# A change to a kernel

A Trainium2 kernel in raw Bass. Each change is traced through the code before it is run; then its result is given, and at the end why.

## The inputs

From the reference program:

~~~python
kernel_name = 'mk_gnn_preln_d2_gnn_r8_32da44'
~~~

The reference program's inputs, by name, type and shape:

~~~text
x: float32 [6250, 64]
src: int32 [200000]
dst: int32 [200000]
edge_attr_64: float32 [200000, 64]
L0_gnn_W: float32 [64, 64]
L0_gnn_b: float32 [64]
L1_gnn_msg_W1: float32 [192, 64]
L1_gnn_msg_b1: float32 [64]
L1_gnn_msg_W2: float32 [64, 64]
L1_gnn_msg_b2: float32 [64]
L1_gnn_upd_W1: float32 [128, 64]
L1_gnn_upd_b1: float32 [64]
L1_gnn_upd_W2: float32 [64, 64]
L1_gnn_upd_b2: float32 [64]
~~~

## The kernel

This version passes the check below. Parts that the changes do not touch are left out, as marked.

~~~python
import concourse.bass as bass
from concourse import mybir
from concourse.alu_op_type import AluOpType as ALU
from contextlib import ExitStack
def gnn_two_layers(nc: bass.Bass, x, src, dst, edge_x, l0_w, l0_b, msg_w1, msg_b1, msg_w2, msg_b2,
                   upd_w1, upd_b1, upd_w2, upd_b2, out):
    f32, i32, bf16, fp16 = mybir.dt.float32, mybir.dt.int32, mybir.dt.bfloat16, mybir.dt.float16
    ACT = mybir.ActivationFunctionType
    AX = mybir.AxisListType.X
    N, D = x.shape
    E = src.shape[0]
    P = 128
    NB = 50
    NP = NB * P
    NFULL, NREST = N // P, N % P
    T = 8
    SB = T * P
    NSB = -(-E // SB)
    U = 4
    NIT = NSB // U
    assert NSB % U == 0 and NP >= N + 64
    CH = -(-E // (P * P))
    COLS = CH * P
    W = 64
    PASSES = -(-N // W)
    HI = 50
    LN_EPS = 1e-5
    SLOTS = 8
    HS = -(-N // P)
    KEYS = HS * SLOTS
    BT = P // SLOTS
    NPART = 3
    BW = 2 * W
    MB, MS = 22, 16
    NMIX = 3
    MBR, MSR = 6, 4
    NCB = NMIX * MB + MBR
    S0 = NCB * BT // T
    assert S0 + NMIX * MS + MSR == NSB and MS % U == 0 and MSR % U == 0 and MB % 2 == 0 and MBR % 2 == 0
    ADDS = MB + MS
    OWN = 7
    OWN_AT = (3, 13)
    assert NMIX * len(OWN_AT) * OWN < NB <= (NMIX * len(OWN_AT) + 1) * OWN + OWN
    NCHUNK = -(-NB // T)
    QUAD_BANK = (0, 1, 6, 7)
    NWT = 15
    PT = 3
    PG = T - PT
    CAP = D
    BINS = 10
    BLK = 5
    BIN_NODES = BLK * P
    CHUNKS = BINS * CAP // P
    SLOTS_G = CHUNKS * P
    NPT = NSB * PT
    GE = PT * P
    ROUNDS = GE // CAP
    CENTRE = ROUNDS // 2 * SLOTS_G
    FAR = 8192.0
    MISSED = 1024.0
    SPLIT = 4 * P
    SPREAD_BANK = (5, 6)
    PICK_BANK = (7, 6, 5)
    PACK_BANK = 7
    NPICK = len(PICK_BANK)
    LEAD = 4
    NCODE = -(-NPT // P)
    RT = 42
    RG = RT // PT
    NR = NPT // RT
    MARK = 512.0
    assert BINS * BLK == NB and CHUNKS == 5 and GE < MARK and ROUNDS * SLOTS_G // 2 <= 2048
    assert NR * RT == NPT and NR % 2 == 0 and RT * BINS <= 512 and NSB % 2 == 0 and LEAD <= U
    src_dram = nc.dram_tensor("src_by_tile", (P, COLS), i32, kind="Internal").ap()
    g_dram = nc.dram_tensor("g_rows", (NP, D), f32, kind="Internal").ap()
    a_dram = nc.dram_tensor("a_rows", (NP, D), f32, kind="Internal").ap()
    b_dram = nc.dram_tensor("b_rows", (NP, D), f32, kind="Internal").ap()
    cnt_dram = nc.dram_tensor("count_by_node", (NB, P), f32, kind="Internal").ap()
    code_dram = nc.dram_tensor("slot_code", (NPT, P), fp16, kind="Internal").ap()
    def wide(ap, axis, n):
        shape = list(ap.shape)
        shape[axis] = n
        return ap.broadcast_to(shape)
    ctx = ExitStack()
    with ctx:
        def sb(name, shape, dt=f32):
            return ctx.enter_context(nc.sbuf_tensor(name, shape, dt))
        def sem(name):
            return ctx.enter_context(nc.semaphore(name))
# ... lines 90 to 138 left out
        X = sb("X", [P, NB, D])
        H = sb("H", [P, NB + 1, D])
        Y = sb("Y", [P, NB, D])
        Z = sb("Z", [P, NB, D])
# ... lines 143 to 160 left out
        wb = sb("wb", [P, U, D])
        eoT = sb("eoT", [P, 2, T, P])
# ... lines 163 to 175 left out
        chunk_cur = sb("chunk_cur", [P, 2, PT, CHUNKS], fp16)
# ... lines 177 to 209 left out
        rank_oh = y_flat[:, 0:o].bitcast(fp16).rearrange("p (a t s) -> p a t s", a=2, t=PT)
        slot_col = y_flat[:, o:o + CHUNKS].bitcast(fp16).rearrange("p (a c) -> p a c", a=2)
# ... lines 212 to 215 left out
        C_USED = -(-(o + CHUNKS * NPART * D) // (T * D))
# ... lines 217 to 222 left out
        psum = ctx.enter_context(nc.psum_tensor("psum", [P, 8, 512], f32))
# ... lines 224 to 286 left out
        acc_add = [sem(f"acc_add{l}") for l in range(3)]
# ... lines 288 to 322 left out
        packed_copied = sem("packed_copied")
        slot_src_done = sem("slot_src_done")
        slot_src_copied = sem("slot_src_copied")
        pick_ready = sem("pick_ready")
        picked = sem("picked")
        picked_copied = sem("picked_copied")
# ... lines 329 to 334 left out
        E_ROWS = E // P - (CH - 1) * P
        E_REST = E - (E // P) * P
        src_v, dst_v = (t[0:(CH - 1) * P * P].rearrange("(c q e) -> q c e", q=P, e=P) for t in (src, dst))
        TAIL = E // P * P
        def ahead(i, k, a):
            return i + (k + a) // U, (k + a) % U
        def at(i, k, a):
            j = k + a
            if isinstance(i, int):
                s = i * U + j
                return (s // U, s % U) if 0 <= s < NSB else None
            return i + j // U, j % U
        def opening(i, k):
            return isinstance(i, int) and i * U + k < 2
        def for_stages(eng, step):
            for k in range(-LEAD, 0):
                step(0, k)
            with eng.Fori(0, NIT - 1) as i:
                for k in range(U):
                    step(i, k)
            for k in range(U):
                step(NIT - 1, k)
        def for_superblocks(eng, step):
            with eng.Fori(0, NIT - 1) as i:
                for k in range(U):
                    step(i, k, False)
            for k in range(U):
                step(NIT - 1, k, True)
        def mixed_bodies(eng, step):
            for j in range(MB):
                step(0, j, body)
            with eng.Fori(1, NMIX) as i:
                for j in range(MB):
                    step(i, j, body)
            for j in range(MBR):
                step(NMIX, j, last_body)
        def gathered_at(j, steps, count):
            q = -(-j * count // steps)
            return q if -(-(j + 1) * count // steps) > q else None
        def order_of_adds(steps, count):
            at = [gathered_at(j, steps, count) for j in range(steps)]
            place_gathered, place_counted, n = [], [], 0
            for j in range(steps):
                if j and at[j - 1] is not None:
                    place_gathered.append(n)
                    n += 1
                place_counted.append(n)
                n += 1
            assert n == steps + count
            return at, place_gathered, place_counted
# ... lines 385 to 387 left out
        def _(sp):
            sp.wait_ge(s_pad, 1)
            for n, (view, t) in enumerate(((dst_v, dst), (src_v, src))):
# ... lines 391 to 397 left out
                if n == 0:
# ... lines 399 to 413 left out
                    for k in range(U):
                        sp.dma_start(wb[0:D, k, :], msg_w1[2 * D:3 * D, :]).then_inc(s_wc, 16)
            sp.wait_ge(s_srci, 1)
            sp.dma_start(src_dram, srci[:, :]).then_inc(s_srcd, 16)
# ... lines 418 to 442 left out
            def load_codes(r, s, k):
                sp.wait_ge(from_slot_ready, r * NSB + s + 1)
                sp.dma_start(code_row[:, k % 2, :].rearrange("p (t e) -> p t e", e=P),
                             wide(code_dram[bass.ds(s * PT, PT), :].rearrange("(a t) e -> a t e", a=1), 0, P)
                             ).then_inc(code_in[k % 2], 16)
            def load_indices(s, k):
                sp.dma_start(idx[:, k, 0:PG], src_dram[:, bass.ds(s * T, PG)]).then_inc(idx_in[1][k], 16)
            def load_edges(s, k, tiles=T, rest=None):
                if rest is None:
                    for half in range(2):
                        sp.dma_start(eo[:, k, half * 4:half * 4 + 4, 0:D],
                                     edge_x[bass.ds(s * SB + half * 4 * P, 4 * P), :].rearrange("(t p) d -> p t d", p=P)
                                     ).then_inc(e_in[k], 16)
                else:
                    sp.dma_start(eo[:, k, 0:tiles, 0:D],
                                 edge_x[s * SB:s * SB + tiles * P, :].rearrange("(t p) d -> p t d", p=P)).then_inc(e_in[k], 16)
                    sp.dma_start(eo[0:rest, k, tiles, 0:D], edge_x[s * SB + tiles * P:E, :]).then_inc(e_in[k], 16)
            def load_window(s, k):
                b0 = sp.value_load(base_i[0:1, bass.ds(s, 1)], min_val=0, max_val=NP - W)
                sp.dma_start(wb[D:2 * D, k, :], b_dram[bass.ds(b0, W), :]).then_inc(b_in[k], 16)
            def load_superblock(r, i, k, tiles=T, rest=None):
                s = i * U + k
                n = r * NSB + s
                if not (isinstance(i, int) and s + 1 >= NSB):
                    sp.wait_ge(added, n + 2)
                    load_indices(s + 1, (k + 1) % U)
                if not (isinstance(i, int) and s == 0):
                    sp.wait_ge(summed[1], n + 1)
                    load_edges(s, k, tiles, rest)
                load_window(s, k)
                load_codes(r, s, k)
# ... lines 474 to 515 left out
        def _(pool):
# ... lines 517 to 543 left out
            def link(ins):
                steps[0] += 1
                ins.then_inc(s_pool, 1)
                pool.wait_ge(s_pool, steps[0])
# ... lines 548 to 559 left out
            G = nc.gpsimd
# ... lines 561 to 591 left out
            def gather(ring, k, visit, table):
                pool.wait_ge(idx_in[ring][k], 16 * visit)
                pool.sem_inc(s_turn, 1)
                for t in range(PG if ring == 1 else T):
                    pool.indirect_dma_start(out=rows[:, k, t, :], out_offset=None, in_=table,
                                            in_offset=bass.IndirectOffsetOnAxis(ap=idx[:, k, t:t + 1], axis=0)
                                            ).then_inc(gathered[ring][k], 16)
            def gather_passes(ring, count, slots, used, table):
                pool.sem_inc(counts_reset[ring], 1)
                with pool.Fori(0, count) as r:
                    with pool.Fori(0, NIT) as i:
                        for k in slots:
                            gather(ring, k, r * NIT + i + 1, table)
                    pool.wait_ge(used, (r + 1) * NSB + U)
                    pool.sem_inc(s_turn, 1)
                    pool.inc_swdge_sem([gathered[ring][k] for k in slots],
                                       [16 * (PG if ring == 1 else T) * NIT for k in slots], mode="sub")
                    pool.sem_inc(counts_reset[ring], 1)
# ... lines 610 to 633 left out
        def _(dve):
            chain = [0]
            def link(ins):
                chain[0] += 1
                ins.then_inc(s_v, 1)
                dve.wait_ge(s_v, chain[0])
            V = nc.vector
# ... lines 641 to 661 left out
            def count_bad(t, ap, limit, op, valid=None):
                link(V.tensor_scalar(t, ap, limit, None, op))
                if valid is not None:
                    link(V.scalar_tensor_tensor(t, valid, 0.0, t, ALU.is_ge, ALU.mult))
                link(V.tensor_reduce(general[:, :], t, AX, ALU.add))
                link(V.tensor_tensor(bad[:, :], bad[:, :], general[:, :], ALU.add))
# ... lines 668 to 724 left out
            NBT = NSB * T // BT
# ... lines 726 to 781 left out
            def bc(t):
                return wide(t[:, :].rearrange("p (b d) -> p b d", d=1), 2, D)
            def layer_norm_relu(n):
                link(V.tensor_reduce(s1[:, :], X[:, :, :], AX, ALU.add))
                link(V.tensor_scalar(mean[:, :], s1[:, :], 1.0 / D, None, ALU.mult))
                link(V.tensor_tensor(Y[:, :, :], X[:, :, :], bc(mean), ALU.subtract))
                link(V.tensor_tensor(Z[:, :, :], Y[:, :, :], Y[:, :, :], ALU.mult))
                V.tensor_reduce(s2[:, :], Z[:, :, :], AX, ALU.add).then_inc(s_var[n], 1)
                dve.wait_ge(s_std[n], 1)
                link(V.reciprocal(rstd[:, :], std[:, :]))
                V.scalar_tensor_tensor(H[:, 1:NB + 1, :], Y[:, :, :], 0.0, bc(rstd), ALU.max, ALU.mult).then_inc(s_hready[n], 1)
            def edge_pass_setup(r, layer):
                link_r(V.tensor_scalar(pass_tmp[:, :], base_pass[:, :], general[:, :], None, ALU.mult))
                link_r(V.scalar_tensor_tensor(base[:, :], base_fast[:, :], fast[:, :], pass_tmp[:, :], ALU.mult, ALU.add))
                link_r(V.tensor_copy(base_i[:, :], base[0:1, :]))
                link_r(V.tensor_scalar(base_pass[:, :], base_pass[:, :], float(W), None, ALU.add))
                base3 = wide(base[:, :].rearrange("p (s t) -> p s t", t=1), 2, T)
                V.tensor_tensor(rel[:, :, :], dst3, base3, ALU.subtract).then_inc(s_pass[layer], 1)
                dve.wait_ge(s_pass[layer], r + 1)
                dve.sem_inc(s_turn, 1)
            s_setup = [None]
            def link_r(ins):
                n, r, s, per = s_setup[0]
                s_setup[0] = (n + 1, r, s, per)
                ins.then_inc(s, 1)
                dve.wait_ge(s, r * per + n + 1)
            def window_onehots(s, out_slot):
                return V.tensor_tensor(out_slot, wide(iota_w.rearrange("p (t c) -> p t c", t=1), 1, T),
                                       wide(rel2[:, bass.ds(s * T, T)].rearrange("p (t c) -> p t c", c=1), 2, W), ALU.is_equal)
# ... lines 811 to 836 left out
            def count_onehots(i, j, g):
                tile = i * MB * BT + j * BT + g * T
                dve.wait_ge(counted, tile + T)
                V.tensor_tensor(one_lo[:, g, :, :], digit[:, :, :],
                                wide(src_lo[:, bass.ds(tile, T)].rearrange("p (c t) -> p c t", c=1), 1, P), ALU.is_equal)
                for t in range(T):
                    V.tensor_scalar(keys[:, g * T + t, :], key_digit[:, :], key_of[:, bass.ds(tile + t, 1)], None,
                                    ALU.is_equal).then_inc(key_ready, 1)
            def slot_sums(i, j):
                V.tensor_scalar(slot_oh[:, j % 2, :], iota_bw[:, :], slot_node[:, bass.ds(i * MB + j - 2, 1)], None, ALU.is_equal)
                dve.wait_ge(multiplied, i * MB + j + 1)
                V.tensor_reduce(part[:, j % 2, :], psum[:, 4 + j % 2, 0:NPART * D].rearrange("p (k d) -> p d k", d=D), AX,
                                ALU.add).then_inc(part_ready, 1)
            def add_counted(i, j, b0, place_):
                dve.wait_ge(placed, i * MB + j - 1)
                dve.wait_ge(acc_add[0], i * ADDS + place_ + 1)
                V.tensor_tensor(acc[0:D, bass.ds(b0, BW)], acc[0:D, bass.ds(b0, BW)], psum[0:D, 6, 0:BW],
                                ALU.add).then_inc(acc_add[0], 1)
            def own_terms(chunk, step, after):
                blocks = slice(chunk * OWN, min(NB, chunk * OWN + OWN)) if isinstance(chunk, int) else bass.ds(chunk * OWN, OWN)
                n = blocks.stop - blocks.start if isinstance(chunk, int) else OWN
                if after is not None:
                    dve.wait_ge(s_own, after)
                if step < 2:
                    per = wide(dis[:, blocks].rearrange("p (b d) -> p b d", d=1), 2, D) if step == 0 else (
                        wide(b_l0[:, :].rearrange("p (b d) -> p b d", b=1), 1, n))
                    V.tensor_tensor(Y[:, blocks, :], Y[:, blocks, :], per, (ALU.mult, ALU.add)[step]).then_inc(s_own, 1)
                else:
                    held = H[:, 1:NB + 1, :]
                    V.tensor_tensor(X[:, blocks, :], X[:, blocks, :], held[:, blocks, :], ALU.add).then_inc(s_own, 1)
            def mixed_step(i, j, order):
# ... lines 868 to 889 left out
                if came is not None:
                    dve.wait_ge(summed[0], i * MS + came + U + 1)
                    dve.wait_ge(acc_add[0], i * ADDS + place_gathered[came] + 1)
                    V.tensor_tensor(acc[0:D, bass.ds(g0, W)], acc[0:D, bass.ds(g0, W)], psum[0:D, 7, 0:W],
                                    ALU.add).then_inc(acc_add[0], 1)
                if started:
                    add_counted(i, j, b0, place_counted[j])
                else:
                    dve.wait_ge(acc_add[0], place_counted[j] + 1)
                    dve.sem_inc(acc_add[0], 1)
            dve.wait_ge(s_acc0, 2)
# ... lines 901 to 904 left out
            for j in range(2):
                b0 = dve.value_load(base_i[0:1, (NCB + j - 2) * 2:(NCB + j - 2) * 2 + 1], min_val=0, max_val=NP - BW)
                slot_sums(NMIX, MBR + j)
                add_counted(NMIX, MBR + j, b0, MBR + MSR + j)
            dve.wait_ge(acc_add[0], NMIX * ADDS + MBR + MSR + 3)
            def all_gathered_passes():
                with dve.Fori(0, passes) as r:
                    s_setup[0] = (0, r, s_pdone[2], 4)
                    edge_pass_setup(r, 2)
                    def onehots_of(i, k):
                        dve.wait_ge(summed[2], r * NSB + i * U + k + 1)
                        window_onehots(i * U + k, onehot0[:, k]).then_inc(onehot[2], 1)
                    def step(i, k, last):
                        n = r * NSB + i * U + k
                        b0 = dve.value_load(base_i[0:1, bass.ds(i * U + k, 1)], min_val=0, max_val=NP - W)
                        if not last or k + 3 < U:
                            onehots_of(*ahead(i, k, 3))
                        dve.wait_ge(acc_add[2], n + 2)
                        dve.wait_ge(summed[2], n + U + 1)
                        V.tensor_tensor(acc[0:D, bass.ds(b0, W)], acc[0:D, bass.ds(b0, W)], psum[0:D, 6 + k % 2, 0:W],
                                        ALU.add).then_inc(acc_add[2], 1)
                    for k in range(3):
                        onehots_of(0, k)
                    for_superblocks(dve, step)
                dve.wait_ge(acc_add[2], passes * NSB + 2)
                dve.sem_inc(s_turn, 1)
            def message_pass_setup(done):
# ... lines 932 to 948 left out
                rel_pe = rel[:, :, PG:T]
                V.tensor_tensor(rel_pe, rel_pe, pe_far.rearrange("p (s t) -> p s t", t=PT), ALU.add).then_inc(s_pass[1], 1)
            def message_passes():
                with dve.Fori(0, passes1) as r:
                    def onehots_of(i, k):
                        dve.wait_ge(summed[1], r * NSB + i * U + k + 1)
                        window_onehots(i * U + k, eo[:, k, :, D:2 * D]).then_inc(onehot[1], 1)
                    def ranks_of(i, k):
                        s = i * U + k
                        V.tensor_tensor(rank_oh[:, k % 2, :, :], wide(digit16[:, 0:P].rearrange("p (t c) -> p t c", t=1), 1, PT),
                                        wide(pe_slot[:, bass.ds(s * PT, PT)].rearrange("p (t c) -> p t c", c=1), 2, P),
                                        ALU.is_equal).then_inc(ranked, 1)
                    def copy_packed(i, k):
                        dve.wait_ge(packed, r * NSB + i * U + k + 1)
                        V.tensor_copy(slot_col[:, k % 2, :], psum[:, PACK_BANK, 0:CHUNKS]).then_inc(packed_copied, 1)
                    def picks(i, k):
                        n = r * NSB + i * U + k
                        if not opening(i, k):
                            dve.wait_ge(picked, NPICK * (n - 1))
                        dve.wait_ge(slot_src_copied, 2 * n + 2)
                        for h in range(BLK):
                            ins = V.tensor_scalar(pick[:, k % 2, h, :], slot_src[:, k % 2, :], node_cmp[:, h:h + 1], None,
                                                  ALU.is_equal)
                        ins.then_inc(pick_ready, 1)
                    def slots_to_edges(i, k):
                        n = r * NSB + i * U + k
                        dve.wait_ge(code_in[k % 2], 16 * code_visit(i, k))
                        if not opening(i, k):
                            dve.wait_ge(returned, n - 1)
                        for c in range(CHUNKS):
                            ins = V.tensor_scalar(from_slot[:, k % 2, c, :], code_row[:, k % 2, :], slot_cmp[:, c:c + 1], None,
                                                  ALU.is_equal)
                        ins.then_inc(from_slot_ready, 1)
                    def code_visit(i, k):
                        return r * (NSB // 2) + i * (U // 2) + k // 2 + 1
                    def add_rows(i, k):
                        n = r * NSB + i * U + k
                        dve.wait_ge(gathered[1][k], 16 * PG * (i + 1))
                        dve.wait_ge(returned, n + 1)
                        V.tensor_tensor(msg[:, k % 2, 0:PG, :], psum[:, 2 + k % 2, 0:PG * D].rearrange("p (t d) -> p t d", d=D),
                                        rows[:, k, 0:PG, :], ALU.add).then_inc(added, 1)
                    def add_sums(i, k):
                        n = r * NSB + i * U + k
                        b0 = dve.value_load(base_i[0:1, bass.ds(i * U + k, 1)], min_val=0, max_val=NP - W)
                        dve.wait_ge(acc_add[1], n + 1)
                        dve.wait_ge(summed[1], n + U + 1)
                        V.tensor_tensor(acc[:, bass.ds(b0, W)], acc[:, bass.ds(b0, W)], psum[:, 4, 0:W],
                                        ALU.add).then_inc(acc_add[1], 1)
                    def step(i, k):
                        if isinstance(i, int) and i == 0 and k == -2:
                            dve.wait_ge(s_bd, 16 * NCHUNK)
                        if isinstance(i, int) and i == 0 and k == -1:
                            dve.wait_ge(counts_reset[1], r + 1)
                            dve.sem_inc(s_turn, 1)
                        for work_, ahead_ in ((onehots_of, 3), (ranks_of, 4), (add_rows, 1), (slots_to_edges, 2), (picks, 3),
                                              (copy_packed, 4), (add_sums, 0)):
                            to = at(i, k, ahead_)
                            if to is not None:
                                work_(*to)
                    for_stages(dve, step)
                    s_setup[0] = (0, r, s_pdone[1], 12)
                    message_pass_setup(link_r)
                    dve.wait_ge(s_pass[1], r + 2)
                    dve.sem_inc(s_turn, 1)
                dve.wait_ge(acc_add[1], passes1 * NSB + 1)
                dve.sem_inc(s_turn, 1)
            with dve.If(passes > 1):
                all_gathered_passes()
# ... lines 1017 to 1024 left out
            def chunk(c):
                return slice(c * T, min(NB, c * T + T))
            def per_node(t, c):
                m = chunk(c).stop - chunk(c).start
                return wide(t[:, chunk(c)].rearrange("p (b d) -> p b d", d=1), 2, D)
            def scale_sums(c):
                dve.wait_ge(s_stT, c + 1)
                for b in range(chunk(c).start, chunk(c).stop):
                    ins = V.scalar_tensor_tensor(Z[:, b, :], psum[:, c % 4, (b % T) * D:(b % T + 1) * D], dis[:, b:b + 1],
                                                 Y[:, b, :], ALU.mult, ALU.add)
                ins.then_inc(s_gelu_in, 1)
            def centre(c):
                cols = chunk(c)
                dve.wait_ge(s_gelu, c + 1)
                link(V.tensor_tensor(X[:, cols, :], X[:, cols, :], Z[:, cols, :], ALU.add))
                link(V.tensor_reduce(s1[:, cols], X[:, cols, :], AX, ALU.add))
                V.scalar_tensor_tensor(Y[:, cols, :], per_node(s1, c), -1.0 / D, X[:, cols, :], ALU.mult, ALU.add
                                       ).then_inc(s_centred, 1)
            def variance(c):
                cols = chunk(c)
                dve.wait_ge(s_square, c + 1)
                V.tensor_reduce(s2[:, cols], Z[:, cols, :], AX, ALU.add).then_inc(s_var[1], 1)
# ... lines 1047 to 1053 left out
            rel_pe = rel[:, :, PG:T]
            V.tensor_tensor(rel_pe, rel_pe, pe_far.rearrange("p (s t) -> p s t", t=PT), ALU.add).then_inc(s_pass[1], 1)
            dve.wait_ge(s_std[1], 1)
            dve.wait_ge(s_centred, NCHUNK)
            link(V.reciprocal(rstd[:, :], std[:, :]))
            def normalise(c):
                cols = chunk(c)
                V.scalar_tensor_tensor(H[:, cols.start + 1:cols.stop + 1, :], Y[:, cols, :], 0.0, per_node(rstd, c), ALU.max, ALU.mult
                                       ).then_inc(s_hready[1], 1)
            def target_rows(c):
                cols = chunk(c)
                m = cols.stop - cols.start
                dve.wait_ge(s_ac, c + 1)
                j = 2 + 2 * (c % 2)
                ps3 = psum[:, j:j + 2, :].rearrange("p a (b d) -> p (a b) d", d=2 * D)[:, 0:m, :]
                b1 = wide(b_msg1[:, :].rearrange("p (b d) -> p b d", b=1), 1, m)
                V.tensor_tensor(Z[:, cols, :], ps3[:, :, D:2 * D], b1, ALU.add).then_inc(s_bc, 1)
            def split_rows(c, part_no):
                cols = chunk(c)
                dve.wait_ge(s_hi if part_no == 1 else s_mid, c + 1)
                of = Y[:, cols, :] if part_no == 1 else split_rest[:, cols, :]
                ins = V.tensor_tensor(split_rest[:, cols, :], of, atab[:, cols, part_no - 1, :], ALU.subtract)
                if part_no == 1:
                    ins.then_inc(s_split_v, 1)
                else:
                    link(ins)
                    V.tensor_copy(atab[:, cols, 2, :], split_rest[:, cols, :]).then_inc(s_tab3, 1)
# ... lines 1081 to 1103 left out
        def _(act):
            act.wait_ge(s_const, 12)
            def sqrt_var(n):
                act.wait_ge(s_var[n], 1)
                nc.scalar.activation(std[:, :], s2[:, :], ACT.Sqrt, bias=eps_t[:, :], scale=1.0 / D).then_inc(s_std[n], 1)
# ... lines 1109 to 1112 left out
            for half in (slice(0, D), slice(D, 2 * D)):
                nc.scalar.activation(w_msg2T[:, half], psum[0:D, 7, 0:D], ACT.Copy).then_inc(s_wTc, 1)
            act.wait_ge(s_wT, 2)
            for half in (slice(0, D), slice(D, 2 * D)):
                nc.scalar.activation(w_agg[:, half], psum[:, 7, 128:128 + D], ACT.Copy).then_inc(s_wTc, 1)
                nc.scalar.activation(w_node[0:1, half], psum[0:1, 7, 256:256 + D], ACT.Copy).then_inc(s_wTc, 1)
            nc.scalar.activation(w_out[:, :], w_upd2[:, :], ACT.Copy, scale=0.5).then_inc(s_wTc, 1)
            act.wait_ge(s_codeT, 1)
# ... lines 1121 to 1125 left out
            def evacuate(i, j, order):
                act.wait_ge(multiplied, i * MB + j + 1)
                for t in range(BT):
                    act.wait_ge(counted, i * MB * BT + j * BT + t + 1 + BT)
                    nc.scalar.activation(counts[:, j % 2, :, t * SLOTS:(t + 1) * SLOTS],
                                         psum[:, t % 4, 0:KEYS].rearrange("p (h m) -> p h m", m=SLOTS), ACT.Copy
                                         ).then_inc(evacuated, 1)
            mixed_bodies(act, evacuate)
            def chunk(c):
                return slice(c * T, min(NB, c * T + T))
# ... lines 1136 to 1144 left out
            def copy_quad(q):
                act.wait_ge(s_quad, q + 1)
                m = min(4, NB - q * 4)
                nc.scalar.activation(hT[D:2 * D, q * 4 * P:(q * 4 + m) * P], psum[D:2 * D, QUAD_BANK[q % 4], 0:m * P], ACT.Copy
                                     ).then_inc(s_quadc, 1)
            def middle_part(c):
                act.wait_ge(s_split_v, c + 1)
                nc.scalar.activation(atab[:, chunk(c), 1, :], split_rest[:, chunk(c), :], ACT.Copy).then_inc(s_mid, 1)
            NQUAD = -(-NB // 4)
# ... lines 1154 to 1171 left out
            with act.Fori(0, passes1) as r:
                def hold_chunks(i, k):
                    n = r * NSB + i * U + k
                    if not opening(i, k):
                        act.wait_ge(packed, n - 1)
                    nc.scalar.activation(chunk_cur[:, k % 2, :, :], chunk_src[:, bass.ds((i * U + k) * PT, PT), :], ACT.Copy
                                         ).then_inc(chunk_held, 1)
                def copy_transposed(i, k):
                    n = r * NSB + i * U + k
                    if not opening(i, k):
                        act.wait_ge(returned, n - 1)
                    for h in range(2):
                        act.wait_ge(transposed, 2 * n + h + 1)
                        nc.scalar.activation(eoT[:, k % 2, h * 4:h * 4 + 4, :],
                                             psum[:, h, :].rearrange("p (t e) -> p t e", e=P), ACT.Copy).then_inc(eoT_ready, 1)
                def copy_slot_src(i, k):
                    n = r * NSB + i * U + k
                    if not opening(i, k):
                        act.wait_ge(pick_ready, n - 1)
                    for part_no, cols in enumerate((slice(0, SPLIT), slice(SPLIT, SLOTS_G))):
                        act.wait_ge(slot_src_done, 2 * n + part_no + 1)
                        nc.scalar.activation(slot_src[:, k % 2, cols], psum[:, SPREAD_BANK[part_no], 0:cols.stop - cols.start],
                                             ACT.Copy).then_inc(slot_src_copied, 1)
                def relu(i, k):
                    n = r * NSB + i * U + k
                    act.wait_ge(added, n + 1 + U)
                    nc.scalar.activation(msg[:, k % 2, 0:PG, :], msg[:, k % 2, 0:PG, :], ACT.Relu).then_inc(relu_done, 1)
                    nc.scalar.activation(msg[:, k % 2, PG:T, :],
                                         psum[:, 2 + k % 2, PG * D:T * D].rearrange("p (t d) -> p t d", d=D), ACT.Relu
                                         ).then_inc(relu_done, 1)
                def copy_picked(i, k):
                    n = r * NSB + i * U + k
                    if not opening(i, k):
                        act.wait_ge(returned, n - 1)
                    for u in range(NPICK):
                        m = min(2, CHUNKS - 2 * u)
                        act.wait_ge(picked, NPICK * n + u + 1)
                        nc.scalar.activation(picked_rows[:, k % 2, 2 * u:2 * u + m, :],
                                             psum[:, PICK_BANK[u], 0:m * NPART * D].rearrange("p (c d) -> p c d", c=m), ACT.Copy
                                             ).then_inc(picked_copied, 1)
                def step(i, k):
                    for work_, ahead_ in ((hold_chunks, 4), (copy_transposed, 2), (copy_slot_src, 3), (relu, 1), (copy_picked, 2)):
                        to = at(i, k, ahead_)
                        if to is not None:
                            work_(*to)
                for_stages(act, step)
            act.wait_ge(s_wt, NWT * 16)
            for c in range(0, NP, 512):
                m = min(512, NP - c)
                q = c // 512
                act.wait_ge(s_u2, q + 1)
                nc.scalar.activation(acc[:, c:c + m], psum[:, q % 4, 0:m], ACT.Relu, bias=b_upd1[:, :]).then_inc(s_u2c, 1)
        @block.tensor
        def _(pe):
            TT = nc.tensor
            pe.wait_ge(s_const, 12)
            def index_transposes(n):
                pe.wait_ge(s_rawf, n + 1)
                for c in range(CH):
                    ins = TT.transpose(psum[:, c // 4, (c % 4) * P:(c % 4 + 1) * P], rawf[:, c, :], ident[:, :])
                    if c % 4 == 3 or c == CH - 1:
                        ins.then_inc(s_tabT, 1)
# ... lines 1234 to 1238 left out
            ins.then_inc(s_tile0, 1)
            TT.matmul(psum[:, 5, 0:NSB], first_row[:, :], dstf[:, 0:NSB * T:T], start=True, stop=True).then_inc(s_tile0, 1)
            for q in range(T):
                ins = TT.matmul(psum[:, 5, 256 + q * CH:256 + (q + 1) * CH], expand[:, q, :], rawf[:, :, 0], start=True, stop=True)
            ins.then_inc(s_slots, 1)
            index_transposes(1)
            pe.wait_ge(s_bad, 1)
            TT.matmul(psum[:, 6, 0:1], ones[:, :], bad[:, :], start=True, stop=True).then_inc(s_badp, 1)
            pe.wait_ge(s_mode, 1)
            passes = pe.value_load(passes_i[0:1, 0:1], min_val=1, max_val=PASSES)
            NHALF = NSB * T // BT // 2
            for half in range(2):
                pe.wait_ge(s_edgeslot, half + 1)
                for b in range(NHALF):
                    col = 128 + half * NHALF + b
# ... lines 1254 to 1261 left out
            with pe.If(passes > 1):
# ... lines 1263 to 1270 left out
                TT.matmul(psum[:, 4, 0:HI], zeros[:, :], zeros[:, 0:HI], start=False, stop=True)
            TT.matmul(psum[:, 7, 0:1], ones[:, :], bad[:, :], start=True, stop=True).then_inc(s_hist, 1)
            pe.wait_ge(s_dis, 1)
            TT.transpose(psum[0:NB, 7, 0:P], cnt[:, :], ident[:, :]).then_inc(s_hist, 1)
# ... lines 1275 to 1312 left out
            TT.matmul(psum[:, 7, 128:128 + D], w_msg2T[:, :], w_upd1[:, :], start=True, stop=True)
            TT.matmul(psum[0:1, 7, 256:256 + D], b_msg2[:, :], w_upd1[:, :], start=True, stop=True).then_inc(s_wT, 1)
            pe.wait_ge(s_wTc, 7)
            pe.wait_ge(s_code, 1)
            TT.matmul(psum[:, 4, 0:1], ones[:, :], far_max[:, :], start=True, stop=True).then_inc(s_crowd, 1)
            for q in range(NCODE):
                m = min(P, NPT - q * P)
# ... lines 1320 to 1327 left out
            def multiply(i, j, q, of):
                if q == 0:
                    pe.wait_ge(evacuated, (i * MB + j) * BT + 4)
                    pe.wait_ge(part_ready, i * MB + j)
                for h in range(q * HS // of, (q + 1) * HS // of):
                    ins = TT.matmul(psum[:, 4 + (j + 1) % 2, 0:NPART * D], counts[:, (j + 1) % 2, h, :],
                                    gtab[:, h, :, :].rearrange("p k d -> p (k d)"), start=(h == 0), stop=(h == HS - 1))
                if q == of - 1:
                    ins.then_inc(multiplied, 1)
            def place(i, j, added_by):
                pe.wait_ge(part_ready, i * MB + j + 1)
                if not isinstance(i, int) or i * MB + j >= 3:
                    pe.wait_ge(acc_add[0], i * ADDS + added_by)
                TT.matmul(psum[0:D, 6, 0:BW], part[:, j % 2, :], slot_oh[:, j % 2, :], start=True, stop=True).then_inc(placed, 1)
            def sum_gathered(i, k, place_gathered):
                pe.wait_ge(onehot[0], i * MS + k + 1)
                pe.wait_ge(gathered[0][k % U], 16 * T * (i * (MS // U) + k // U + 1))
                if k >= 1:
                    pe.wait_ge(acc_add[0], i * ADDS + place_gathered[k - 1] + 2)
                elif not (isinstance(i, int) and i == 0):
                    pe.wait_ge(acc_add[0], i * ADDS + (body[1][MS - 1] + 2 - ADDS))
                for t in range(T):
                    ins = TT.matmul(psum[0:D, 7, 0:W], rows[:, k % U, t, :], onehot0[:, k % U, t, :],
                                    start=(t == 0), stop=(t == T - 1))
                ins.then_inc(summed[0], 1)
            def mixed_step(i, j, order):
                at, place_gathered, place_counted = order
                first = isinstance(i, int) and i * MB + j
                for t in range(BT):
# ... lines 1357 to 1359 left out
                    TT.matmul(psum[:, t % 4, 0:KEYS], one_lo[:, t // T, :, t % T], keys[:, t, :],
                              start=True, stop=True).then_inc(counted, 1)
                    if t >= 2 and (not isinstance(i, int) or first >= 1):
                        multiply(i, j, t - 2, BT - 2)
# ... lines 1364 to 1371 left out
            with pe.If(passes > 1):
                pe.sem_inc(summed[2], U)
                pe.sem_inc(acc_add[2], 2)
                with pe.Fori(0, passes) as r:
                    pe.wait_ge(counts_reset[2], r + 1)
                    pe.sem_inc(s_turn, 1)
                    with pe.Fori(0, NIT) as i:
                        for k in range(U):
                            n = r * NSB + i * U + k
                            pe.wait_ge(onehot[2], n + 1)
                            pe.wait_ge(gathered[2][k], 16 * T * (i + 1))
                            pe.wait_ge(acc_add[2], n + 1)
                            for t in range(T):
                                ins = TT.matmul(psum[0:D, 6 + k % 2, 0:W], rows[:, k, t, :], onehot0[:, k, t, :],
# ... lines 1386 to 1395 left out
            NQUAD = -(-NB // 4)
            def transpose_quad(q):
                if q == 0:
                    pe.wait_ge(s_gelu_in, NCHUNK)
                if q >= 4:
                    pe.wait_ge(s_quadc, q - 3)
                pe.wait_ge(s_hready[1], q // 2 + 1)
                for b in range(4 * q, min(NB, 4 * q + 4)):
                    ins = TT.transpose(psum[:, QUAD_BANK[q % 4], (b % 4) * P:(b % 4 + 1) * P],
                                       H[:, b:b + 2, :].rearrange("p b d -> p (b d)"), ident[:, :])
                ins.then_inc(s_quad, 1)
            def source_and_target_rows(c):
                pe.wait_ge(s_quadc, min(NQUAD, 2 * c + 2))
                if c >= 2:
                    pe.wait_ge(s_ac, c - 1)
                    pe.wait_ge(s_bc, c - 1)
                for b in range(c * T, min(NB, c * T + T)):
                    j = 2 + 2 * (c % 2) + (b % T) // 4
                    ins = TT.matmul(psum[:, j, (b % 4) * 2 * D:(b % 4 + 1) * 2 * D], hT[:, b * P:(b + 1) * P], w_ab[:, :],
                                    start=True, stop=True)
                ins.then_inc(s_ab, 1)
# ... lines 1417 to 1432 left out
            passes1 = pe.value_load(passes1_i[0:1, 0:1], min_val=1, max_val=PASSES * ROUNDS)
            with pe.Fori(0, passes1) as r:
                def transpose_edges(i, k):
                    n = r * NSB + i * U + k
                    pe.wait_ge(onehot[1], n + 1)
                    pe.wait_ge(e_in[k], 32 * (r * NIT + i + 1))
                    for h in range(2):
                        if not (isinstance(i, int) and i * U + k == 0):
                            pe.wait_ge(eoT_ready, 2 * n - 1 + h)
                        for t in range(h * 4, h * 4 + 4):
                            ins = TT.transpose(psum[:, h, (t % 4) * P:(t % 4 + 1) * P], eo[:, k, t, :], ident[:, :])
                        ins.then_inc(transposed, 1)
                def edge_and_target_terms(k, t, alone):
                    for half in (0, D):
                        ins = TT.matmul(psum[half:half + D, 2 + k % 2, t * D:(t + 1) * D], eoT[:, k % 2, t, half:half + D],
                                        wb[:, k, :], start=True, stop=alone)
                    return ins
                def gathered_tiles(i, k):
                    n = r * NSB + i * U + k
                    pe.wait_ge(b_in[k], 16 * (r * NIT + i + 1))
                    for t in range(PG):
                        if t % 4 == 0:
                            pe.wait_ge(eoT_ready, 2 * n + t // 4 + 1)
                        edge_and_target_terms(k, t, True)
                def picked_tiles(i, k):
                    n = r * NSB + i * U + k
                    pe.wait_ge(from_slot_ready, n + 3)
                    pe.wait_ge(picked_copied, NPICK * (n + 1))
                    for t in range(PT):
                        edge_and_target_terms(k, PG + t, False)
                        to = psum[:, 2 + k % 2, (PG + t) * D:(PG + t + 1) * D]
                        for c in range(CHUNKS):
                            for h in range(NPART):
                                ins = TT.matmul(to, from_slot[:, k % 2, c, t * P:(t + 1) * P],
                                                picked_rows[:, k % 2, c, h * D:(h + 1) * D],
                                                start=False, stop=(c == CHUNKS - 1 and h == NPART - 1))
                    ins.then_inc(returned, 1)
                def sum_messages(i, k):
                    n = r * NSB + i * U + k
                    pe.wait_ge(relu_done, 2 * n + 2)
                    pe.wait_ge(acc_add[1], n + 1)
                    for t in range(T):
                        half = (t % 2) * D
                        ins = TT.matmul(psum[half:half + D, 4, 0:W], msg[:, k % 2, t, :], eo[:, k, t, D:2 * D],
                                        start=(t < 2), stop=(t >= T - 2))
                    ins.then_inc(summed[1], 1)
                def pack_slots(i, k):
                    n = r * NSB + i * U + k
                    pe.wait_ge(ranked, n + 1)
                    pe.wait_ge(chunk_held, n + 1)
                    if not opening(i, k):
                        pe.wait_ge(picked_copied, NPICK * (n - 2) + 1)
                    for t in range(PT):
                        ins = TT.matmul(psum[:, PACK_BANK, 0:CHUNKS], rank_oh[:, k % 2, t, :], chunk_cur[:, k % 2, t, :],
                                        start=(t == 0), stop=(t == PT - 1))
                    ins.then_inc(packed, 1)
                def spread_slot_src(i, k):
                    n = r * NSB + i * U + k
                    pe.wait_ge(packed_copied, n + 1)
                    if not opening(i, k):
                        pe.wait_ge(picked_copied, NPICK * (n - 1))
                    elif k == 1:
                        pe.wait_ge(slot_src_copied, 2 * n)
                    for part_no, chunks in enumerate((range(0, SPLIT // P), range(SPLIT // P, CHUNKS))):
                        for c in chunks:
                            ins = TT.matmul(psum[:, SPREAD_BANK[part_no], (c - chunks[0]) * P:(c - chunks[0] + 1) * P],
                                            wide(slot_col[:, k % 2, c:c + 1], 1, P), ident16[:, :], start=True, stop=True)
                        ins.then_inc(slot_src_done, 1)
                def pick_rows(i, k):
                    n = r * NSB + i * U + k
                    pe.wait_ge(pick_ready, n + 1)
                    for u in range(NPICK):
                        if u == 0:
                            pe.wait_ge(packed_copied, n + (2 if later(i, k, 1) else 1))
                        elif u == 1:
                            pe.wait_ge(slot_src_copied, 2 * n + (4 if later(i, k, 1) else 2))
                        for c in range(2 * u, min(2 * u + 2, CHUNKS)):
                            for h in range(BLK):
                                for half in range(2):
                                    ins = TT.matmul(psum[half * CAP:(half + 1) * CAP, PICK_BANK[u],
                                                         (c % 2) * NPART * D:(c % 2 + 1) * NPART * D],
                                                    pick[:, k % 2, h, c * P + half * CAP:c * P + (half + 1) * CAP],
                                                    atab[:, (2 * c + half) * BLK + h, :, :].rearrange("p k d -> p (k d)"),
                                                    start=(h == 0), stop=(h == BLK - 1))
                        ins.then_inc(picked, 1)
                def later(i, k, a):
                    return at(i, k, a) is not None
                def step(i, k):
                    for work_, ahead_ in ((gathered_tiles, 1), (picked_tiles, 1), (transpose_edges, 2), (spread_slot_src, 3),
                                          (pick_rows, 2), (pack_slots, 4), (sum_messages, 0)):
                        to = at(i, k, ahead_)
                        if to is not None:
                            work_(*to)
                pe.wait_ge(s_tab3, NCHUNK)
                for_stages(pe, step)
            pe.wait_ge(acc_add[1], passes1 * NSB + 1)
            pe.wait_ge(s_cntr, 16)
            HB = 512 // P
            def hidden(c):
                m = min(512, NP - c)
                q = c // 512
                if q >= 4:
                    pe.wait_ge(s_u2c, q - 3)
                TT.matmul(psum[:, q % 4, 0:m], w_node[:, :], hT[:, c:c + m], start=True, stop=False)
                TT.matmul(psum[:, q % 4, 0:m], w_agg[:, :], acc[:, c:c + m], start=False, stop=True).then_inc(s_u2, 1)
            def output(b):
                c = b // T
                if b % T == 0 and c >= 2:
                    pe.wait_ge(s_u3c, c - 1)
                if b % HB == 0:
                    pe.wait_ge(s_u2c, b // HB + 1)
                ins = TT.matmul(psum[:, 4 + c % 2, (b % T) * D:(b % T + 1) * D], acc[:, b * P:(b + 1) * P], w_out[:, :],
                                start=True, stop=True)
                if b % T == T - 1 or b == NB - 1:
                    ins.then_inc(s_u3, 1)
# ... lines 1548 to 1554 left out
_INS = ['x', 'src', 'dst', 'edge_attr_64', 'L0_gnn_W', 'L0_gnn_b', 'L1_gnn_msg_W1', 'L1_gnn_msg_b1', 'L1_gnn_msg_W2',
        'L1_gnn_msg_b2', 'L1_gnn_upd_W1', 'L1_gnn_upd_b1', 'L1_gnn_upd_W2', 'L1_gnn_upd_b2']
def kernel(**inputs):
# ... lines 1558 to 1563 left out
    for name in _INS:
        a = _np.ascontiguousarray(inputs[name])
        arrays[f"in_{name}_dram"] = a
        args.append(nc.dram_tensor(f"in_{name}_dram", a.shape, _mybir.dt.from_np(a.dtype), kind="ExternalInput").ap())
    args.append(nc.dram_tensor("out_0_dram", inputs['x'].shape, _mybir.dt.float32, kind="ExternalOutput").ap())
# ... lines 1569 to 1572 left out
~~~

## The check

Each version is built for the chip and then run in the instruction-level simulator with its race detector on. The run must end, and the outputs must be finite and agree with the reference within bounds. A version can fail by a data race, a semaphore race, a deadlock, NaN or inf, wrong values, a read of memory that it has not written, or a refusal by the build. The simulator fills memory that was never written with NaN and refuses most reads of bytes that still belong to an earlier tile. The race detector takes semaphore waits and drains, with what follows from them, as order. Queue order serves between TensorE's matmuls and transposes, except in the row-tile case below; on another engine it does not order a compute instruction's write after an earlier compute instruction's read, whatever the distance. It also counts as data races, when nothing orders them, two engines on one PSUM bank and 32-partition quadrant, reads included; two matmuls from different row tiles of one tiling mode into one bank and quadrant; and two Pool instructions in which different Q7 cores both read or both write the same 16 partitions, the cores being counted from each operand's start partition. A wait on an engine's compute instruction covers its earlier compute instructions. Most reads of SBUF or PSUM bytes last written under another tensor's name are refused, padding included.

## Change 1, to the kernel above

~~~diff
--- before.py
+++ after.py
@@ -61,7 +61,8 @@
     SPLIT = 4 * P
     SPREAD_BANK = (5, 6)
     PICK_BANK = (7, 6, 5)
-    PACK_BANK = 7
+    PACK_BANK = 4
+    PACK_COLS = slice(W, W + CHUNKS)
     NPICK = len(PICK_BANK)
     LEAD = 4
     NCODE = -(-NPT // P)
@@ -960,7 +961,7 @@
                                         ALU.is_equal).then_inc(ranked, 1)
                     def copy_packed(i, k):
                         dve.wait_ge(packed, r * NSB + i * U + k + 1)
-                        V.tensor_copy(slot_col[:, k % 2, :], psum[:, PACK_BANK, 0:CHUNKS]).then_inc(packed_copied, 1)
+                        V.tensor_copy(slot_col[:, k % 2, :], psum[:, PACK_BANK, PACK_COLS]).then_inc(packed_copied, 1)
                     def picks(i, k):
                         n = r * NSB + i * U + k
                         if not opening(i, k):
@@ -1000,8 +1001,8 @@
                         if isinstance(i, int) and i == 0 and k == -1:
                             dve.wait_ge(counts_reset[1], r + 1)
                             dve.sem_inc(s_turn, 1)
-                        for work_, ahead_ in ((onehots_of, 3), (ranks_of, 4), (add_rows, 1), (slots_to_edges, 2), (picks, 3),
-                                              (copy_packed, 4), (add_sums, 0)):
+                        for work_, ahead_ in ((add_rows, 0), (ranks_of, 4), (onehots_of, 3), (copy_packed, 4), (picks, 3),
+                                              (slots_to_edges, 2), (add_sums, 0)):
                             to = at(i, k, ahead_)
                             if to is not None:
                                 work_(*to)
@@ -1210,7 +1211,7 @@
                                              psum[:, PICK_BANK[u], 0:m * NPART * D].rearrange("p (c d) -> p c d", c=m), ACT.Copy
                                              ).then_inc(picked_copied, 1)
                 def step(i, k):
-                    for work_, ahead_ in ((hold_chunks, 4), (copy_transposed, 2), (copy_slot_src, 3), (relu, 1), (copy_picked, 2)):
+                    for work_, ahead_ in ((hold_chunks, 4), (copy_slot_src, 3), (relu, 0), (copy_transposed, 2), (copy_picked, 2)):
                         to = at(i, k, ahead_)
                         if to is not None:
                             work_(*to)
@@ -1442,35 +1443,33 @@
                         for t in range(h * 4, h * 4 + 4):
                             ins = TT.transpose(psum[:, h, (t % 4) * P:(t % 4 + 1) * P], eo[:, k, t, :], ident[:, :])
                         ins.then_inc(transposed, 1)
-                def edge_and_target_terms(k, t, alone):
-                    for half in (0, D):
-                        ins = TT.matmul(psum[half:half + D, 2 + k % 2, t * D:(t + 1) * D], eoT[:, k % 2, t, half:half + D],
-                                        wb[:, k, :], start=True, stop=alone)
-                    return ins
-                def gathered_tiles(i, k):
+                def edge_and_target_terms(i, k):
                     n = r * NSB + i * U + k
                     pe.wait_ge(b_in[k], 16 * (r * NIT + i + 1))
-                    for t in range(PG):
+                    for t in range(T):
                         if t % 4 == 0:
                             pe.wait_ge(eoT_ready, 2 * n + t // 4 + 1)
-                        edge_and_target_terms(k, t, True)
-                def picked_tiles(i, k):
+                        for half in (0, D):
+                            TT.matmul(psum[half:half + D, 2 + k % 2, t * D:(t + 1) * D], eoT[:, k % 2, t, half:half + D],
+                                      wb[:, k, :], start=(t == 0), stop=False)
+                def return_rows(i, k):
                     n = r * NSB + i * U + k
                     pe.wait_ge(from_slot_ready, n + 3)
                     pe.wait_ge(picked_copied, NPICK * (n + 1))
                     for t in range(PT):
-                        edge_and_target_terms(k, PG + t, False)
                         to = psum[:, 2 + k % 2, (PG + t) * D:(PG + t + 1) * D]
                         for c in range(CHUNKS):
                             for h in range(NPART):
                                 ins = TT.matmul(to, from_slot[:, k % 2, c, t * P:(t + 1) * P],
                                                 picked_rows[:, k % 2, c, h * D:(h + 1) * D],
-                                                start=False, stop=(c == CHUNKS - 1 and h == NPART - 1))
+                                                start=False, stop=(t == PT - 1 and c == CHUNKS - 1 and h == NPART - 1))
                     ins.then_inc(returned, 1)
                 def sum_messages(i, k):
                     n = r * NSB + i * U + k
                     pe.wait_ge(relu_done, 2 * n + 2)
                     pe.wait_ge(acc_add[1], n + 1)
+                    if later(i, k, LEAD):
+                        pe.wait_ge(packed_copied, n + LEAD + 1)
                     for t in range(T):
                         half = (t % 2) * D
                         ins = TT.matmul(psum[half:half + D, 4, 0:W], msg[:, k % 2, t, :], eo[:, k, t, D:2 * D],
@@ -1480,10 +1479,10 @@
                     n = r * NSB + i * U + k
                     pe.wait_ge(ranked, n + 1)
                     pe.wait_ge(chunk_held, n + 1)
-                    if not opening(i, k):
-                        pe.wait_ge(picked_copied, NPICK * (n - 2) + 1)
+                    if not isinstance(i, int) or i * U + k >= LEAD:
+                        pe.wait_ge(acc_add[1], n - LEAD + 1)
                     for t in range(PT):
-                        ins = TT.matmul(psum[:, PACK_BANK, 0:CHUNKS], rank_oh[:, k % 2, t, :], chunk_cur[:, k % 2, t, :],
+                        ins = TT.matmul(psum[:, PACK_BANK, PACK_COLS], rank_oh[:, k % 2, t, :], chunk_cur[:, k % 2, t, :],
                                         start=(t == 0), stop=(t == PT - 1))
                     ins.then_inc(packed, 1)
                 def spread_slot_src(i, k):
@@ -1502,10 +1501,13 @@
                     n = r * NSB + i * U + k
                     pe.wait_ge(pick_ready, n + 1)
                     for u in range(NPICK):
-                        if u == 0:
-                            pe.wait_ge(packed_copied, n + (2 if later(i, k, 1) else 1))
+                        if u == 0 and not (isinstance(i, int) and i * U + k == 0):
+                            pe.wait_ge(picked_copied, NPICK * (n - 1) + 1)
                         elif u == 1:
-                            pe.wait_ge(slot_src_copied, 2 * n + (4 if later(i, k, 1) else 2))
+                            if later(i, k, 1):
+                                pe.wait_ge(slot_src_copied, 2 * n + 4)
+                            else:
+                                pe.wait_ge(picked_copied, NPICK * n)
                         for c in range(2 * u, min(2 * u + 2, CHUNKS)):
                             for h in range(BLK):
                                 for half in range(2):
@@ -1518,8 +1520,8 @@
                 def later(i, k, a):
                     return at(i, k, a) is not None
                 def step(i, k):
-                    for work_, ahead_ in ((gathered_tiles, 1), (picked_tiles, 1), (transpose_edges, 2), (spread_slot_src, 3),
-                                          (pick_rows, 2), (pack_slots, 4), (sum_messages, 0)):
+                    for work_, ahead_ in ((spread_slot_src, 3), (transpose_edges, 2), (pack_slots, 4), (pick_rows, 2),
+                                          (sum_messages, 0), (edge_and_target_terms, 1), (return_rows, 1)):
                         to = at(i, k, ahead_)
                         if to is not None:
                             work_(*to)
~~~

### Trace

1. The hunks in order.
- Constants: `PACK_BANK` goes from 7 to 4, and `PACK_COLS` = columns 64 to 68 (W=64, CHUNKS=5).
- DVE `copy_packed` reads those columns.
- DVE step order becomes add_rows(s), ranks(s+4), onehots(s+3), copy_packed(s+4), picks(s+3), slots_to_edges(s+2), add_sums(s). add_rows was one step ahead.
- ACT order becomes hold(s+4), copy_slot_src(s+3), relu(s), copy_transposed(s+2), copy_picked(s+2).
- PE: the edge terms are one function with `start=(t == 0)`, and `return_rows` accumulates on top (banks 2, 3).
- PE: `sum_messages` gains a `packed_copied` wait.
- PE: `pack_slots` swaps `picked_copied` for `acc_add[1]`.
- PE: `pick_rows` swaps its bank-7 wait and its tail wait.
- PE order becomes spread(s+3), transpose(s+2), pack(s+4), pick(s+2), sum(s), edge(s+1), return(s+1).

2. Operands. Bank 4 holds sums in columns 0 to 63 and packs in 64 to 68, within 512. `copy_packed` takes one PSUM input on DVE, which is legal. No SBUF size changes.

3. Written bits in banks 2 and 3. The Trainium skill's PSUM page says a first matmul clears bits over the bank and the quadrants written, and that a later one overwrites where a bit is clear. At t=0 the matmul on partitions 0-63 clears quadrants 0 and 1, and the one on 64-127 clears quadrants 2 and 3. Both come before t=1. Do the t=1..7 matmuls with start=False add stale data? Their columns are clear, so each overwrites once. `return_rows` then adds to columns 320-511 with bits set on all 128 partitions. No later start touches this bank until edge(s+3). The sums are as before. The stop flag now falls only on the last returned tile; the page says it has no observable effect.

4. Written bits in bank 4. The pack group (three matmuls) and the sum group (eight) are each contiguous on PE. Each start clears the other's bits after that group has ended; data stays. No sum is lost.

5. Bank 4 collisions, PE against DVE. Sum(s) against the copy_packed(s+4) read: sum waits `packed_copied` >= n+5, and copy_packed(s+4) raises it to n+5. Pack(s+4) against the add_sums(s-1) read: the wait is `acc_add[1]` >= n-LEAD+1 = s+1. The count starts at 1 (add_sums(0) waits 1), and add_sums(s-1) makes it s+1. Exact. Pack(s+4) against copy_packed(s+3): the removed wait did not carry this. Spread(s+3), earlier in the same PE step, waits `packed_copied` s+4, which is copy_packed(s+3). At step -3, spread(0) waits 1 before pack(1).

6. Pass edges for bank 4. Packs 0..3 skip the `acc_add` wait. In pass r>=1, does pack(0) meet the last add_sums read? Pack(0) waits `ranked`, raised by a DVE instruction after the last add_sums and after `dve.wait_ge(s_pass[1], r + 2)`; a wait covers earlier DVE work. In the first pass, bank 4 was last read by the row-table phase. Pack waits `s_tab3` = NCHUNK and `chunk_held`, from DVE and ACT, whose queues have that phase behind them. The middle of that phase is left out. In the tail (last four steps), `later(i, k, LEAD)` is false and no pack is open; the last copy_packed was waited on at step NSB-5.

7. Banks 7, 6, 5 in `pick_rows`. For u=0 the wait is picked_copied >= 3(n-1)+1, which is the bank-7 copy of n-1. n=0 skips it; in a later pass the previous return waited for all picked copies. For u=1 with n+1 existing, slot_src_copied 2n+4 covers both spread banks of n+1, and spread(n+1) itself waited picked_copied 3n. For the last n no spread follows; the wait is picked_copied 3n, and its own spread's copy is behind pick_ready, since picks waits 2n+2. u=2 on bank 5 is covered by the same waits.

8. Banks 2 and 3 reuse. Edge(s+1) overwrites the bank of s-1. Sum(s) just before it waits relu_done 2s+2, so relu(s), and through it add_rows(s), is complete. The readers of s-1 are behind. `returned` s+1 lets add_rows(s) read, and edge(s+1) is in the other bank.

9. SBUF slots under the new order.
- msg slot s%2: add_rows(s) waits returned s+1. PE return(s) comes after sum(s-1) and sum(s-2), so the reader is done. relu(s) waits added s+1+U.
- slot_col: copy_packed(s+4) now precedes picks(s+3), whose wait once helped. Does spread(s+2) still read? copy_packed waits packed s+5, and pack(s+4) follows spread(s+3) on PE. Covered.
- rank_oh: ranks(s+4) has no wait of its own, but copy_packed(s+3) in the previous DVE step waited packed s+4, past pack(s+2).
- eoT: copy_transposed(s+2) waits returned s+1, after edge(s). chunk_cur, pick, slot_src, picked_rows and from_slot keep their waits; none relied on add_rows being early.
- wb slot: load_window(s+2) follows `summed[1]` for sum(s-2) on SP, after edge(s-2).

10. Deadlock, steady step s. Assume all step s-1 work can finish.
- PE spread(s+3): packed_copied s+4 and picked_copied 3(s+2), both step s-1.
- PE transpose(s+2): eoT_ready from step s-1; e_in(s+2) from SP, which needs added s+4. With the initial U=4 that is add_rows(s-1), done in DVE step s-1. Codes(s+2) need slots_to_edges(s), step s-2.
- PE pack(s+4): ranked s+5 from DVE step s after add_rows(s), which needs return(s) of PE step s-1 and gathers whose indices need only add_rows(s-4).
- DVE onehots(s+3): summed s+4, initial U, so sum(s-1), PE step s-1.
- DVE copy_packed(s+4): pack, just done. ACT copy_slot_src(s+3): spread, done. ACT relu(s): add_rows(s), done.
- PE pick(s+2) then sum(s): slot_src_copied 2s+8, relu_done 2s+2, packed_copied s+5, all met.
- PE edge and return(s+1): eoT and slots_to_edges from step s-1, copy_picked(s+1) from ACT step s-1.
- DVE picks, slots, add_sums: slot_src_copied from ACT, returned s+1, sum(s).
No cycle.

11. First trips and tail. Step -4 does pack(0), hold(0), ranks(0), copy_packed(0). Step -1 does edge(0) and return(0) on PE, needing transposes at -2, slots_to_edges(0) at -2 and copy_picked(0) at -2. Step 0 does add_rows(0), relu(0), sum(0). SP superblock 3 needs added 5, i.e. add_rows(0) in step 0, and is used in step 1. In the tail, add_rows(NSB-1) runs in the last step, so `added` still reaches (r+1)*NSB+U before Pool subtracts; the `counts_reset` wait at k=-1 precedes add_rows(0).

12. Weighing. The riskiest new access is bank 4 shared by packs and sums. It is closed by `pe.wait_ge(packed_copied, n + LEAD + 1)` and `pe.wait_ge(acc_add[1], n - LEAD + 1)`, with spread's wait for consecutive packs. The remaining doubt is in the left-out SP loop and message_pass_setup, and in how the stop flag is treated. The forecast is a pass.

Verdict before the run: it passes the check (chance of passing: 85 in 100).

### Result

The version passed the check. It also gave the right result on a Trainium2 chip.

## Why change 1 passed

A near version failed with a data race:

~~~text
PsumBankConflict: PSUM bank conflict (core 0): PE WRITE(psum) and the earlier Activation READ(psum) both use PSUM bank 6, partitions 0-31, and nothing orders them: the earlier instruction is Activation instruction #3160 and engine PE is only synchronized with Activation instructions through #3159.
Prior Instruction I-11817 : ACT Activation wait:S[picked]>=R[Activation_tmp_11814] out=[dt.bfloat16@Y_set+2444:[[6400, 128], [1, 384]]] in=[dt.float32@psum_set+3072:[[4096, 128], [1, 384]], 0, 1, 0] func=ActivationFunctionType.Copy  update:S[picked_copied]++1
[cut]
~~~

From that version to this one:

~~~diff
--- before.py
+++ after.py
@@ -1505,5 +1505,8 @@
                             pe.wait_ge(picked_copied, NPICK * (n - 1) + 1)
                         elif u == 1:
-                            pe.wait_ge(slot_src_copied, 2 * n + (4 if later(i, k, 1) else 2))
+                            if later(i, k, 1):
+                                pe.wait_ge(slot_src_copied, 2 * n + 4)
+                            else:
+                                pe.wait_ge(picked_copied, NPICK * n)
                         for c in range(2 * u, min(2 * u + 2, CHUNKS)):
                             for h in range(BLK):
~~~

The easiest place to break was PSUM bank 6 (`PICK_BANK[1]`) in the last `pick_rows` of a pass. Before the change, `picked_tiles(s+1)` ran ahead of `pick_rows(s+2)` and waited `picked_copied` for `NPICK * (n + 1)`, so every copy of the previous superblock was done. Now `return_rows`, which holds that wait, runs after `pick_rows`.

For other superblocks, `spread_slot_src` of n+1 precedes it and waits `picked_copied` 3n (at the opening there is no older copy in that pass). `slot_src_copied` 2n+4 then covers the spread reads. The last superblock has no such spread. Its line `pe.wait_ge(picked_copied, NPICK * n)` covers all three copies of n-1.

The near version waited there only for `slot_src_copied` 2n+2, already implied by `pick_ready`. Its message names an ACT `picked_copied` read at psum+3072 = 6·512, width 384: the u=1 copy. PE is ordered only through #3159, likely the u=0 copy obtained by `NPICK * (n - 1) + 1`. The PE writer is not named; it is likely a u=1 matmul of the last superblock's `pick_rows`, the only one whose wait differs between the two versions.

The deciding rule is in the check and the PSUM page of the Trainium skill: PE and ACT may not use one bank and quadrant unordered.

The trace in hindsight. Step 7 decided it: for the last n "no spread follows; the wait is picked_copied 3n", the very line that the near version lacked. Step 12 ranked bank 4 as the riskiest access, while the near failure lay in bank 6, which step 7 had closed. Steps 6 and 12 rested partly on left-out lines (the row-table phase, the SP loop, `message_pass_setup`). The pass settles those doubts and the stop flag for the simulator only on the paths that this run took; the chip's right result agrees for the run made.

To carry over. When a reorder moves a stage that holds a wait behind another user of the same PSUM bank, recheck the last trip separately: a neighbouring stage that covers the bank in the middle may not run there.
